# A change to a kernel

A Trainium2 kernel in raw Bass. Each change is traced through the code before it is run; then its result is given, and at the end why.

## The inputs

The reference program's inputs, by name, type and shape:

~~~text
x: float32 [8, 128, 128]
ctx_1024: float32 [8, 128, 128]
mask_Bx1xSxS2_if1: int32 [8, 1, 128, 128]
mask_BxSx1_ff1: float32 [8, 128, 1]
L0_xattn_Wv: float32 [128, 128]
L0_xattn_bv: float32 [128]
L0_xattn_Wk: float32 [128, 128]
L0_xattn_bk: float32 [128]
L0_xattn_Wq: float32 [128, 128]
L0_xattn_bq: float32 [128]
L0_xattn_Wo: float32 [128, 128]
L0_xattn_bo: float32 [128]
L0_xattn_rel_emb: float32 [128, 128]
L0_ffn_clip_x: float32 [1]
L0_ffn_clip_down: float32 [1]
L0_ffn_w_gate: float32 [352, 128]
L0_ffn_w_up: float32 [352, 128]
L0_ffn_w_down: float32 [128, 352]
L1_xattn_wq_w: float32 [128, 128]
L1_xattn_wq_b: float32 [128]
L1_xattn_wk_w: float32 [128, 128]
L1_xattn_wk_b: float32 [128]
L1_xattn_wv_w: float32 [128, 128]
L1_xattn_wv_b: float32 [128]
L1_xattn_wo_w: float32 [128, 128]
L1_xattn_wo_b: float32 [128]
L1_ffn_wqkv: float32 [2, 128, 1536]
L1_ffn_q_scale: float32 [2, 64]
L1_ffn_k_scale: float32 [2, 64]
L1_ffn_wo: float32 [2, 512, 128]
L1_ffn_ln_g: float32 [2, 128]
L1_ffn_ln_b: float32 [2, 128]
L1_ffn_w1: float32 [2, 128, 682]
L1_ffn_b1: float32 [2, 682]
L1_ffn_w2: float32 [2, 341, 128]
L1_ffn_b2: float32 [2, 128]
~~~

## The kernel

This version passes the check below. Parts that the changes do not touch are left out, as marked.

~~~python
from contextlib import ExitStack
import numpy as np
import concourse.bass as bass
from concourse import mybir
F32 = mybir.dt.float32
BF16 = mybir.dt.bfloat16
I32 = mybir.dt.int32
I8 = mybir.dt.int8
ALU = mybir.AluOpType
ACT = mybir.ActivationFunctionType
AX = mybir.AxisListType
P = 128
NB = 8
T = NB * P
H, D = 16, 8
G, HG = 2, 8
LH, LD = 8, 64
FT0 = (128, 128, 96)
I0 = sum(FT0)
FT1 = (128, 128, 85)
HID = sum(FT1)
QC = 8
NCH = P // QC
RING = 4
BANKS = 6
LAG = 4
EPS = 1e-5
MASKED = -float(2 ** 66)
BANDED = -float(2 ** 100)
QMAX = 127.0
SOFT = 1.0 / float(np.sqrt(np.float32(D)))
C_IDENT, C_SHIFT, C_BAND, C_ROWMASK, C_ROT, C_BANDX, C_END = 0, 128, 256, 384, 392, 648, 648 + 128
A_WQ, A_WK, A_WV, A_WO, A_BV, A_BO, A_BQK, A_REL, A_AM, A_END = 0, 256, 512, 640, 768, 896, 1024, 1028, 1028 + 512, 1548
B_WQ, B_WK, B_WV, B_WO, B_BV, B_BO, B_BQK, B_END = 0, 128, 256, 384, 512, 640, 768, 770
Q_WG, Q_WU, Q_WD, Q_CLIP, Q_END = 0, 384, 768, 1120, 1122
# ... lines 36 to 46 left out
def second_attention_pack(wq, wk, wv, wo, bq, bk, bv, bo):
    row = lambda b: np.broadcast_to(b, (P, P))
    return np.ascontiguousarray(np.concatenate([wq, wk, wv, wo, row(bv), row(bo), bq[:, None], bk[:, None]], 1))
# ... lines 50 to 69 left out
def build(nc, x_d, ctxT_d, maskT_d, const_d, l0_d, ffn0_d, l1_d, f_d, out_d):
    with ExitStack() as stack:
        def sb(name, shape, dt=F32):
            return stack.enter_context(nc.sbuf_tensor(name, [P, *shape], dt))
        sems = {}
        def sem(name):
            if name not in sems:
                sems[name] = stack.enter_context(nc.semaphore(name))
            return sems[name]
        X = sb("X", [NB, P])
        zv = sb("zv", [D + 1 + 2 * NB * H * (D + 1)])
        Y = sb("Y", [NB, P])
        ctxT = sb("ctxT", [T])
        YT = sb("YT", [T])
# ... lines 84 to 100 left out
        RSIZE = RING * 2 * NB * QC * HG
# ... lines 102 to 108 left out
        PT = sb("PT", [HG * NB * P])
        mneg = sb("mneg", [4, 4], BF16)
        O = sb("O", [NB, P])
        OT = sb("OT", [NB, P])
# ... lines 113 to 151 left out
        def view(base, at, *shape):
            size = int(np.prod(shape))
            names = "abcd"[:len(shape)]
            v = base[:, at:at + size]
            return v if len(shape) == 1 else v.rearrange(f"p ({' '.join(names)}) -> p {' '.join(names)}",
                                                         **dict(zip(names, shape)))
        Z = view(zv[:, :], 0, NB, P)
        VP0 = zv[:, :]
        ps = stack.enter_context(nc.psum_tensor("ps", [P, 8, 512], F32))
# ... lines 161 to 170 left out
        HG_ = view(big, 4096, 3, T)
        gelu = view(big, 7168, 4, 256)
        blkf = blk[:, :, :, :, :].rearrange("p a b c d -> p (a b c d)").bitcast(F32)
        OA = full[:, 3, :].rearrange("p (j c) -> p j c", j=2)
        OU = full[:, 3, 0:512].rearrange("p (j c) -> p j c", j=2)
        PA = (view(blkf, 4096, HG, NB, P), view(big, 0, HG, NB, P))
        VPAD = view(blkf, 0, D + 1 + 2 * NB * H * (D + 1))
        kblk = view(blkf, 4096, HG, NB, P)
        R = view(blkf, 0, 2, T)
        SQ = view(blkf, 4096, T)
        T2 = view(blkf, 5120, T)
        QT = view(blkf, 6144, 2, 4, P)
        KT = view(blkf, 7168, 2, 4, P)
        VL = view(blkf, 9216, 3, LH, LD)
        LOT = full[:, 0, 0:512].rearrange("p (a b) -> p a b", a=4)
        hT = full[:, 1, :].rearrange("p (n t) -> p n t", n=NB)
        def one_query_twice(c):
            g, q = c // NCH, (c % NCH) * QC
            src = (part, part1)[g][:, :, :].rearrange("p b (n t o) -> p (b n) t o", n=NB, o=1)
            return src[:, :, q:q + QC, :].to_broadcast([P, 2 * NB, QC, 2])
# ... lines 191 to 215 left out
        def _(pe):
            mm, tr = nc.tensor.matmul, nc.tensor.transpose
            def add(out, l, r, start=False):
                return mm(out, l, r, start=start, stop=False, skip_group_check=True)
            def transpose_norm(k, lo=0, hi=NB):
                for n in range(lo, hi):
                    pe.wait_ge(sem("y"), NB * k + n + 1)
                    i = tr(ps[:, 6 + n // 4, (n % 4) * P:(n % 4 + 1) * P], Y[:, n, :], ident)
                    if n % 4 == 3:
                        i.then_inc(sem("yT_ps"), 1)
            def project(wx, w, src, g, which):
                for c in range(2):
                    i = mm(ps[:, 2 * which + c, :], wx[:, w + P * g:w + P * (g + 1)],
                           src[:, 512 * c:512 * (c + 1)], start=True, stop=True)
                i.then_inc(sem("proj_ps"), 1)
            def second_keys(c):
                i = mm(ps[:, c, :], w_x1[:, B_WK:B_WK + P], ctxT[:, 512 * c:512 * (c + 1)], start=True, stop=True)
                if c == 1:
                    i.then_inc(sem("proj_ps"), 1)
            def values(c, bank, w):
                for n in range(4 * c, 4 * c + 4):
                    i = mm(ps[:, bank, (n % 4) * P:(n % 4 + 1) * P], ctxT[:, P * n:P * (n + 1)],
                           w, start=(n % 4 == 0), stop=True, skip_group_check=True)
                i.then_inc(sem("v_ps"), 1)
            def turn_first_o(h):
                pe.wait_ge(sem("o_norm"), 3 + h)
                for n in range(4 * h, 4 * h + 4):
                    i = tr(ps[:, h, (n % 4) * P:(n % 4 + 1) * P], O[:, n, :], ident)
                i.then_inc(sem("oT_ps"), 1)
            def project_first_o(h):
                pe.wait_ge(sem("oT"), 1 + h)
                for n in range(4 * h, 4 * h + 4):
                    i = mm(ps[:, 2 + h, (n % 4) * P:(n % 4 + 1) * P], OT[:, n, :], w_x[:, A_WO:A_WO + P],
                           start=(n % 4 == 0), stop=True, skip_group_check=True)
                i.then_inc(sem("wo_ps"), 1)
            def turn_second_o(h):
                pe.wait_ge(sem("o_norm"), 8 + 4 * h)
                if h == 1:
                    pe.wait_ge(sem("zT"), 1)
                for n in range(4 * h, 4 * h + 4):
                    i = tr(ps[:, 7, (n % 4) * P:(n % 4 + 1) * P], O[:, n, :], ident)
                i.then_inc(sem("oT_ps"), 1)
            def project_second_o(h):
                pe.wait_ge(sem("oT"), 3 + h)
                for n in range(4 * h, 4 * h + 4):
                    i = mm(ps[:, 7, (n % 4) * P:(n % 4 + 1) * P], OT[:, n, :], w_x1[:, B_WO:B_WO + P],
                           start=(n % 4 == 0), stop=True, skip_group_check=True)
                i.then_inc(sem("wo_ps"), 1)
# ... lines 264 to 300 left out
            def turn_last_chunk(c):
                pe.wait_ge(sem("st_copied"), c + 1)
                pe.wait_ge(sem("expd"), c - 4)
                for j in range(4):
                    i = tr(last_turned[:, P * j:P * (j + 1)], St_b[:, c % 4, P * j:P * (j + 1)], ident_b[:, :])
                i.then_inc(sem("last_turned"), 1)
            def shift_chunk(c):
                pe.wait_ge(sem("chunk_max"), c + 1)
                for j in range(4):
                    i = add(ps[:, c % BANKS, P * j:P * (j + 1)],
                            mneg[:, c % 4, j:j + 1].to_broadcast([P, P]), negid_b[:, :])
                i.then_inc(sem("shifted"), 1)
# ... lines 313 to 327 left out
            def turn_outputs_back(g, c):
                pe.wait_ge(sem("oa_taken"), 2 * g + c + 1)
                for k in range(4):
                    i = tr(ps[:, 6 + c, P * k:P * (k + 1)], OA[:, c, P * k:P * (k + 1)], ident)
                i.then_inc(sem("oa_back"), 1)
# ... lines 333 to 373 left out
            def unread(n, bank):
                for k in range(n):
                    mm(ps[:, bank, :], ident_b[:, :], rel3[:, 0, :, :].rearrange("p g c -> p (g c)"), start=True, stop=True)
            def spread_max(k):
                pe.wait_ge(sem("pmax"), k + 1)
                mm(ps[:, 5, 0:P], pmax[:, k:k + 1].to_broadcast([P, P]), ident, start=True, stop=True).then_inc(sem("spread"), 1)
# ... lines 380 to 414 left out
            def turn_rows1(h):
                for n in range(4 * h, 4 * h + 4):
                    pe.wait_ge(sem("y"), 2 * NB + n + 1)
                    i = tr(ps[:, 6 + h, (n % 4) * P:(n % 4 + 1) * P], Y[:, n, :], ident)
                i.then_inc(sem("yT_ps"), 1)
            def queries1(h):
                pe.wait_ge(sem("yT"), 5 + h)
                mm(ps[:, (4, 7)[h], :], w_x1[:, B_WQ:B_WQ + P], YT[:, 512 * h:512 * (h + 1)], start=True, stop=True)\
                    .then_inc(sem("proj_ps"), 1)
# ... lines 424 to 438 left out
            def turn1(u):
                pe.wait_ge(sem("exp1"), u + 1)
                for c in range(2):
                    if u >= 1:
                        pe.wait_ge(sem("pt1"), 2 * (u - 1) + c + 1)
                    for j in range(4):
                        i = tr(ps[:, 4 + c, P * j:P * (j + 1)], S1[:, u % 2, P * (4 * c + j):P * (4 * c + j + 1)], ident)
                    i.then_inc(sem("turned1"), 1)
# ... lines 447 to 470 left out
            def turn_first_z():
                pe.wait_ge(sem("res_added"), 5)
                for n in range(4):
                    pe.wait_ge(sem("z_in"), n + 1)
                    i = tr(ps[:, 7, n * P:(n + 1) * P], Z[:, n, :], ident)
                i.then_inc(sem("zT_ps"), 1)
            def turn_second_z():
                pe.wait_ge(sem("lexp"), 4)
                for n in range(4, NB):
                    pe.wait_ge(sem("z_in"), n + 1)
                    i = tr(ps[:, 4, (n % 4) * P:(n % 4 + 1) * P], Z[:, n, :], ident)
                i.then_inc(sem("zT_ps"), 1)
            def turn_next_z(i, q):
                j = q % 4
                pe.wait_ge(sem("z_down"), q + 1)
                pe.wait_ge(sem("lexp"), 2 * i + 2)
                for n in range(2):
                    t = tr(ps[:, 4, P * n:P * (n + 1)], Z[:, 2 * j + n, :], ident)
                t.then_inc(sem("zT_ps"), 1)
# ... lines 490 to 516 left out
            def score_band(i):
                if i >= 1:
                    pe.wait_ge(sem("lexp"), 2 * i)
                for c in range(2):
                    for s in range(2):
                        d, r = 64 * s, 64 * ((s + c) % 2)
                        add(ps[d:d + 64, 3 + c, :], ident_b[r:r + 64, r:r + 64],
                            band_b[r:r + 64, c, :].rearrange("p (o k) -> p o k", o=1).to_broadcast([64, 4, P]), start=True)
            def score(i):
                score_band(i)
                score_heads(i)
            def score_heads(i):
                pe.wait_ge(sem("kT"), i + 1)
                for h in range(LH):
                    d, j = 64 * (h % 2), h // 2
                    m = add(ps[:, 3 + h % 2, P * j:P * (j + 1)], QT[d:d + 64, i % 2, j, :], KT[d:d + 64, i % 2, j, :])
                m.then_inc(sem("lscores"), 1)
# ... lines 534 to 543 left out
            def turn_p_half(i, c):
                if i + 1 < 2 * NB:
                    pe.wait_ge(sem("kT"), i + 2)
                pe.wait_ge(sem("p_norm"), 2 * i + c + 1)
                for j in range(4):
                    t = tr(ps[:, 5 + c, P * j:P * (j + 1)], S1[:, i % 2, P * (4 * c + j):P * (4 * c + j + 1)], ident)
                t.then_inc(sem("pT_ps"), 1)
            def turn_p(i):
                turn_p_half(i, 0)
                turn_p_half(i, 1)
# ... lines 554 to 562 left out
            def shift_tokens(i, q):
                j = q % 4
                pe.wait_ge(sem("z"), 2 * q + 2)
                pe.wait_ge(sem("lexp"), 2 * i + 1 if i < 2 * NB else 4 * NB)
                if i >= 2 * NB:
                    pe.wait_ge(sem("yT"), 6 + q)
                mm(ps[:, 3, 0:P].rearrange("p (n e) -> p n e", n=2), const[:, C_SHIFT:C_SHIFT + P],
                   Z[:, 2 * j:2 * j + 2, 64:128], start=True, stop=True).then_inc(sem("shift_ps"), 1)
            def turn_norm(i, q):
                j = q % 4
                pe.wait_ge(sem("lexp"), 2 * i + 1 if i < 2 * NB else 4 * NB)
                for n in range(2):
                    pe.wait_ge(sem("y"), 3 * NB + 2 * q + n + 1)
                    t = tr(ps[:, 3, P * n:P * (n + 1)], Y[:, 2 * j + n, :], ident)
                t.then_inc(sem("yT_ps"), 1)
            def hidden_third(q, t, first):
                l, j = divmod(q, 4)
                r = FT1[t]
                for m in range(2):
                    x = mm(ps[0:r, first + t, 256 * m:256 * (m + 1)],
                           w_f[:, l, F_W1 + HID * m + P * t:F_W1 + HID * m + P * t + r],
                           YT[:, 256 * j:256 * (j + 1)], start=(m == 0), stop=True, skip_group_check=True)
                x.then_inc(sem("w1_ps"), 1)
            def hidden_wait(i, q):
                pe.wait_ge(sem("yT"), 7 + q)
                pe.wait_ge(sem("rotated"), min(i + 3, 2 * NB))
                pe.wait_ge(sem("qkv_read"), min(i + 3, 2 * NB))
                if hidden_done[0]:
                    pe.wait_ge(sem("ghid"), 3 * hidden_done[0])
                hidden_done[0] += 1
            def last_hidden():
                pe.wait_ge(sem("yT"), 14)
                pe.wait_ge(sem("loT"), 2 * NB)
                for t in range(3):
                    hidden_third(7, t, 4)
# ... lines 598 to 606 left out
            def down(i, q):
                l, j = divmod(q, 4)
                pe.wait_ge(sem("ghid"), 3 * q + 3)
                pe.wait_ge(sem("z"), min(i - 1, 2 * NB))
                if i > 2 * NB:
                    pe.wait_ge(sem("result"), q - 4)
# ... lines 613 to 681 left out
                    pe.wait_ge(sem("halves"), 1)
# ... lines 683 to 698 left out
                    pe.wait_ge(sem("halves"), q + 2)
# ... lines 700 to 708 left out
            def quarter_hidden_tile(i):
# ... lines 710 to 717 left out
                pe.wait_ge(sem("yT"), 7 + q)
                pe.wait_ge(sem("qkv_read"), min(i + 3, 2 * NB))
                if hidden_done[0]:
                    pe.wait_ge(sem("ghid"), 3 * hidden_done[0])
# ... lines 722 to 739 left out
            pe.wait_ge(sem("halves"), 7)
# ... lines 741 to 747 left out
            pe.wait_ge(sem("halves"), 8)
# ... lines 749 to 754 left out
        def _(dve):
            v = nc.vector
            done = [0]
            def step(i):
                i.then_inc(sem("dve_steps"), 1)
                done[0] += 1
            def settle():
                dve.wait_ge(sem("dve_steps"), done[0])
            def norm(k, src, dst, name, lo=0, hi=NB):
                moments(k, src, lo, hi)
                normalise(k, src, dst, name, lo, hi)
            step(v.memset(mv[:, :, 2:3], EPS))
            settle()
            def moments(k, src, lo, hi):
                for n in range(lo, hi):
                    step(v.bn_stats(stats[:, n, :], src[:, n, :]))
                settle()
                for n in range(lo, hi):
                    step(v.bn_aggr(mv[:, n, 0:2], stats[:, n, :]))
                settle()
                v.tensor_reduce(ve[:, lo:hi], mv[:, lo:hi, 1:3], AX.X, ALU.add).then_inc(sem("ln_var"), 1)
            def normalise(k, src, dst, name, lo, hi):
                dve.wait_ge(sem("ln_var"), k + 1)
                dve.wait_ge(sem("ln_root"), k + 1)
                newton(ve[:, lo:hi], r0[:, lo:hi], nt[:, :, lo:hi], rstd[:, lo:hi])
                for n in range(lo, hi):
                    v.tensor_scalar(dst[:, n, :], src[:, n, :], mv[:, n, 0:1], rstd[:, n:n + 1],
                                    ALU.subtract, ALU.mult).then_inc(sem(name), 1)
# ... lines 783 to 855 left out
            def add_projection(a, c):
                dve.wait_ge(sem("bias_added"), a + 1)
                dve.wait_ge(sem("wo_ps"), 2 * a + c + 1)
                x = X[:, 4 * c:4 * c + 4, :]
                v.tensor_tensor(x, ps[:, (2 + c, 7)[a], :].rearrange("p (n e) -> p n e", n=4), x, ALU.add)\
                    .then_inc(sem("res_added"), 1)
                dve.wait_ge(sem("res_added"), 4 * a + c + 1)
            def quantise(src, inv, tmp, out, name):
                step(v.tensor_scalar(tmp, src, inv, None, ALU.mult))
                settle()
                v.tensor_copy(out, tmp).then_inc(sem(name), 1)
# ... lines 867 to 950 left out
                    split_query_step(c - 2)
                if c in (6, 8, 10):
                    settle()
                    split_key_step((c - 6) // 2)
                if c == NCH + 1:
                    dve.wait_ge(sem("clip_exp"), 1)
                    step(v.tensor_scalar(sig[:, :], clipe[:, :], 1.0, None, ALU.add))
                    settle()
                    step(v.reciprocal(sig[:, :], sig[:, :]))
                if c in (18, 19, 20, 21, 22, 24, 25):
                    quantise_weight((18, 19, 20, 21, 22, 24, 25).index(c))
            divide(0, 1)
            divide(1, 0)
            divide(1, 1)
            add_projection(0, 0)
            moments(1, X, 0, 4)
            add_projection(0, 1)
            normalise(1, X, Y, "y", 0, 4)
            def largest_row(c):
                dve.wait_ge(sem("y"), NB + 4 * c + 4)
                step(v.tensor_reduce(ymax[:, c:c + 1], Y[:, 4 * c:4 * c + 4, :], AX.XY, ALU.max, apply_absolute_value=True))
            moments(2, X, 4, NB)
            largest_row(0)
            normalise(2, X, Y, "y", 4, NB)
            largest_row(1)
            settle()
            v.tensor_tensor(pmax[:, 0:1], ymax[:, 0:1], ymax[:, 1:2], ALU.max).then_inc(sem("pmax"), 1)
            def activation_scale(k):
                dve.wait_ge(sem("spread"), k + 1)
                step(v.tensor_reduce(gmax[:, k:k + 1], ps[:, 5, 0:P], AX.X, ALU.max))
                settle()
                step(v.tensor_scalar(asc[:, k:k + 1], gmax[:, k:k + 1], sig[:, k:k + 1], 1.0 / QMAX, ALU.mult, ALU.mult))
                settle()
                step(v.reciprocal(ainv[:, k:k + 1], asc[:, k:k + 1]))
                settle()
            activation_scale(0)
            for c in range(2):
                dve.wait_ge(sem("yT"), 3 + c)
                v.tensor_scalar(int8[:, c, :], YT[:, 512 * c:512 * (c + 1)], ainv[:, 0:1], None, ALU.mult).then_inc(sem("x_int8"), 1)
            dve.wait_ge(sem("x_int8"), 2)
            v.tensor_copy(xq[:, 512:1024], int8[:, 1, :]).then_inc(sem("xq_last"), 1)
            v.tensor_scalar(gusc[:, :], wsc[:, 0:6], asc[:, 0:1], None, ALU.mult).then_inc(sem("gu_scale"), 1)
            dve.wait_ge(sem("gu_scale"), 1)
            for u in range(6):
                c, t, r = u // 3, u % 3, FT0[u % 3]
                h = HID0[0:r, t, 512 * c:512 * (c + 1)]
                dve.wait_ge(sem("silu"), u + 1)
                v.scalar_tensor_tensor(h, ps[0:r, 2 * (u % 2) + 1, :], gusc[0:r, 3 + t:4 + t], silu[0:r, u % 2, :],
                                       ALU.mult, ALU.mult).then_inc(sem("hid"), 1)
                dve.wait_ge(sem("hid"), u + 1)
                step(v.tensor_reduce(hmax[0:r, u:u + 1], h, AX.X, ALU.max, apply_absolute_value=True))
            settle()
            v.tensor_reduce(pmax[:, 1:2], hmax[:, :], AX.X, ALU.max).then_inc(sem("pmax"), 1)
            activation_scale(1)
            for c in range(2):
                for t, r in enumerate(FT0):
                    v.tensor_scalar(int8[0:r, 3 * c + t, :], HID0[0:r, t, 512 * c:512 * (c + 1)], ainv[0:r, 1:2], None, ALU.mult)\
                        .then_inc(sem("h_int8"), 1)
                if c == 0:
                    dve.wait_ge(sem("h_int8"), 3)
                    v.tensor_copy(hq[0:r, 2, 0:512], int8[0:r, 2, :]).then_inc(sem("hq_last"), 1)
            def add_feed_forward(c):
                dve.wait_ge(sem("down_ps"), c + 1)
                t = St[:, c, :].rearrange("p (n e) -> p n e", n=4)
                x = X[:, 4 * c:4 * c + 4, :]
                step(v.scalar_tensor_tensor(t, ps[:, 6 + c, :].rearrange("p (n e) -> p n e", n=4), asc[:, 1:2],
                                            sdrow[:, :].rearrange("p (o e) -> p o e", o=1).to_broadcast([P, 4, P]),
                                            ALU.mult, ALU.mult))
                settle()
                v.tensor_tensor(x, t, x, ALU.add).then_inc(sem("res_added"), 1)
                dve.wait_ge(sem("res_added"), 3 + c)
            dve.wait_ge(sem("rows_ones"), 1)
            add_feed_forward(0)
            moments(3, X, 0, 4)
            take_values(1, 0)
            normalise(3, X, Y, "y", 0, 4)
            add_feed_forward(1)
            moments(4, X, 4, NB)
            take_values(1, 1)
            dve.wait_ge(sem("ln_var"), 5)
            dve.wait_ge(sem("ln_root"), 5)
            newton(ve[:, 4:NB], r0[:, 4:NB], nt[:, :, 4:NB], rstd[:, 4:NB], "rows_scaled")
            def divide_batch(n):
                dve.wait_ge(sem("o_back"), n + 1)
                o = ps[:, 7, 0:2 * P].rearrange("p (x c) -> p x c", c=32)[:, :, 0:2 * (D + 1)]                    .rearrange("p x (k c) -> p x k c", k=2)
                r = rec[:, 2 * (n % 2):2 * (n % 2) + 2, :].rearrange("p x (j k) -> p (x j) k", k=2)
                step(v.reciprocal(r, o[:, :, :, D]))
                settle()
                v.tensor_tensor(O[:, n, :].rearrange("p (k x d) -> p x k d", k=2, d=D), o[:, :, :, 0:D],
                                r.rearrange("p x (k o) -> p x k o", o=1).to_broadcast([P, H // 2, 2, D]),
                                ALU.mult).then_inc(sem("o_norm"), 1)
            for u in range(G * NB):
                s = ps[:, 2 * (u % 2):2 * (u % 2) + 2, :].rearrange("p b (h k) -> p (b h) k", k=P)
                dve.wait_ge(sem("scores1"), u + 1)
                step(v.tensor_reduce(m1[:, u % 2, :], s, AX.X, ALU.max))
                if u == 12:
                    add_projection(1, 0)
                    moments(5, X, 0, 4)
                settle()
                if u >= 2:
                    dve.wait_ge(sem("turned1"), 2 * (u - 1))
                v.tensor_tensor(S1[:, u % 2, :].rearrange("p (h k) -> p h k", h=HG), s,
                                m1[:, u % 2, :].rearrange("p (h o) -> p h o", o=1).to_broadcast([P, HG, P]),
                                ALU.subtract).then_inc(sem("less_max"), 1)
                if u in (5, 7, 9):
                    divide_batch((u - 5) // 2)
                elif u == 10:
                    divide_batch(3)
                elif u == 12:
                    normalise(5, X, Z, "z_in", 0, 4)
            heads = lambda t: t.rearrange("p (s h j) -> p s h j", s=2, h=LH)
            def rotate(i):
                l = i // NB
                dve.wait_ge(sem("squared"), i + 1)
                u = ps[:, 0:2, :].rearrange("p s (h j) -> p s h j", h=LH)
                tab = tabs[:, l, :, :, :].rearrange("p c s (o j) -> p c s o j", o=1)
                if i == 0:
                    dve.wait_ge(sem("tables"), 1)
                if i >= 2:
                    dve.wait_ge(sem("qkT_ps"), i - 1)
                if i >= 1:
                    dve.wait_ge(sem("pair_sum"), i)
                step(v.tensor_tensor(heads(R[:, i % 2, :]), u, tab[:, 0].to_broadcast([P, 2, LH, LD]), ALU.mult))
                t2 = heads(T2)
                step(v.tensor_tensor(t2[:, :, :, 0:32], u[:, :, :, 32:64],
                                     tab[:, 1, :, :, 0:32].to_broadcast([P, 2, LH, 32]), ALU.mult))
                v.tensor_tensor(t2[:, :, :, 32:64], u[:, :, :, 0:32],
                                tab[:, 1, :, :, 32:64].to_broadcast([P, 2, LH, 32]), ALU.mult)\
                    .then_inc(sem("rotated"), 1)
            def sum_squares(i):
                dve.wait_ge(sem("squared"), i + 1)
                step(v.tensor_reduce(ss_floor[:, :, 0], SQ.rearrange("p (h j) -> p h j", j=LD), AX.X, ALU.add))
                settle()
                v.tensor_reduce(ss[:, :], ss_floor[:, :, :], AX.X, ALU.max).then_inc(sem("ss"), 1)
            def unit_norm(i):
                dve.wait_ge(sem("root"), i + 1)
                dve.wait_ge(sem("pair_sum"), i + 1)
                newton(ss[:, :], lr0[:, :], lnt, lr[:, :])
                r = R[:, i % 2, :].rearrange("p (h j) -> p h j", j=LD)
                v.tensor_tensor(r, r, lr[:, :].rearrange("p (h o) -> p h o", o=1).to_broadcast([P, 2 * LH, LD]),
                                ALU.mult).then_inc(sem("rope"), 1)
            def largest(i):
                dve.wait_ge(sem("lscores"), i + 1)
                if i >= 2:
                    dve.wait_ge(sem("lexp"), 2 * (i - 1))
                v.tensor_reduce(lneg[:, i % 2, :], ps[:, 3:5, :].rearrange("p b (h k) -> p (b h) k", k=P),
                                AX.X, ALU.max, negate=True).then_inc(sem("lmax"), 1)
            def add_output(i):
                n = i % NB
                dve.wait_ge(sem("lwo_ps"), i + 1)
                if i >= NB:
                    dve.wait_ge(sem("z_down"), n // 2 + 1)
                v.tensor_tensor(Z[:, n, :], ps[:, 7, 0:P], Z[:, n, :], ALU.add).then_inc(sem("z"), 1)
            def normalise_p(i, c):
                dve.wait_ge(sem("lexp"), 2 * i + c + 1)
                r = lrec[:, 4 * c:4 * c + 4]
                step(v.reciprocal(r, lsum[:, i % 2, 4 * c:4 * c + 4]))
                settle()
                p = S1[:, i % 2, 512 * c:512 * (c + 1)].rearrange("p (h k) -> p h k", h=4)
                v.tensor_tensor(p, p, r.rearrange("p (h o) -> p h o", o=1).to_broadcast([P, 4, P]), ALU.mult)\
                    .then_inc(sem("p_norm"), 1)
            def gate_third(q, t):
                l, j = divmod(q, 4)
                r = FT1[t]
                dve.wait_ge(sem("gelu"), 3 * q + t + 1)
                v.scalar_tensor_tensor(HG_[0:r, t, 256 * j:256 * (j + 1)], ps[0:r, t + 4 * (q == 7), 0:256],
                                       w_f[0:r, l, F_B1 + t:F_B1 + t + 1], gelu[0:r, (3 * q + t) % 4, :],
                                       ALU.add, ALU.mult).then_inc(sem("ghid"), 1)
            def gate(q):
                for t in range(3):
                    gate_third(q, t)
            def add_down(q):
                j = q % 4
                dve.wait_ge(sem("z_bias"), q + 1)
                dve.wait_ge(sem("w2_ps"), q + 1)
                z = Z[:, 2 * j:2 * j + 2, :]
                v.tensor_tensor(z, ps[:, 7, 0:256].rearrange("p (n e) -> p n e", n=2), z, ALU.add)\
                    .then_inc(sem("z_down") if q < 4 else sem("result"), 1)
            def quarter_moments(q):
                dve.wait_ge(sem("halves"), q + 1)
                moments(7 + q, O, 2 * (q % 4), 2 * (q % 4) + 2)
            def quarter_rows(q):
                normalise(7 + q, O, Y, "y", 2 * (q % 4), 2 * (q % 4) + 2)
            rotate(0)
            sum_squares(0)
            divide_batch(4)
            unit_norm(0)
            divide_batch(5)
            rotate(1)
            sum_squares(1)
            largest(0)
            divide_batch(6)
            unit_norm(1)
            for i in range(4):
                if i >= 1:
                    largest(i)
                if i == 0:
                    divide_batch(7)
                if i >= 1:
                    unit_norm(i + 1)
                if i == 1:
                    normalise(6, X, Z, "z_in", 4, NB)
                normalise_p(i, 0)
                normalise_p(i, 1)
                rotate(i + 2)
                sum_squares(i + 2)
                if i == 0:
                    add_projection(1, 1)
                    moments(6, X, 4, NB)
                if i >= 1:
                    add_output(i - 1)
                if i == 3:
                    quarter_moments(0)
            for i in range(4, 2 * NB, 2):
                largest(i)
                unit_norm(i + 1)
                quarter_rows((i - 4) // 2)
                if i + 2 < 2 * NB:
                    rotate(i + 2)
                normalise_p(i, 0)
                normalise_p(i, 1)
                if i + 2 < 2 * NB:
                    sum_squares(i + 2)
                add_output(i - 1)
                if i + 2 == 2 * NB:
                    break
                i, q = i + 1, (i - 4) // 2
                for t in range(3):
                    gate_third(q, t)
                largest(i)
                unit_norm(i + 1)
                normalise_p(i, 0)
                normalise_p(i, 1)
                add_down(q)
                rotate(i + 2)
                quarter_moments(q + 1)
                sum_squares(i + 2)
                add_output(i - 1)
            largest(2 * NB - 1)
            normalise_p(2 * NB - 1, 0)
            normalise_p(2 * NB - 1, 1)
            quarter_moments(6)
            add_output(2 * NB - 2)
            quarter_rows(6)
            add_output(2 * NB - 1)
            gate(5)
            quarter_moments(7)
            quarter_rows(7)
            add_down(5)
            gate(6)
            gate(7)
            add_down(6)
            add_down(7)
        @block.scalar
        def _(act):
            a = nc.scalar.activation
            done = [0]
            def step(i):
                i.then_inc(sem("act_steps"), 1)
                done[0] += 1
            def settle():
                act.wait_ge(sem("act_steps"), done[0])
            def root(x, tmp, out, name):
                step(a(tmp, x, ACT.Ln))
                settle()
                a(out, tmp, ACT.Exp, scale=-0.5).then_inc(sem(name), 1)
            def norm_root(k):
                if k == 0:
                    lo, hi = 0, NB
                elif k < 7:
                    lo, hi = 4 - 4 * (k % 2), 8 - 4 * (k % 2)
                else:
                    lo, hi = 2 * ((k - 7) % 4), 2 * ((k - 7) % 4) + 2
                act.wait_ge(sem("ln_var"), k + 1)
                root(ve[:, lo:hi], lnv[:, lo:hi], r0[:, lo:hi], "ln_root")
            def take_projection(k, w, slot, bank, bias, first=None):
                act.wait_ge(sem("proj_ps"), k + 1)
                src = ps[:, bank:bank + 2, :].rearrange("p b c -> p (b c)")
                if first is not None:
                    step(a(first, src, ACT.Identity, bias=w[:, bias:bias + 1]))
                a(full[:, slot, :], src, ACT.Identity, bias=w[:, bias:bias + 1]).then_inc(sem("proj"), 1)
            def take_norm(k, c, scale=1.0, bias=0.0):
                act.wait_ge(sem("yT_ps"), 2 * k + c + 1)
                a(YT[:, 512 * c:512 * (c + 1)], ps[:, 6 + c, :], ACT.Identity, bias=bias, scale=scale)\
                    .then_inc(sem("yT"), 1)
            def take_output(k, c):
                act.wait_ge(sem("oT_ps"), 2 * k + c + 1)
                a(OT[:, 4 * c:4 * c + 4, :], ps[:, (c, 7)[k], :].rearrange("p (n e) -> p n e", n=4), ACT.Copy)\
                    .then_inc(sem("oT"), 1)
            roots = "natural_log_exp_and_others"
            nc.scalar.preload_act_table_set(roots)
            norm_root(0)
            act.wait_ge(sem("l0_in"), 16)
            act.wait_ge(sem("rel_cast"), 1)
            a(relX[0:64], relU[0:64], ACT.Copy).then_inc(sem("lower"), 1)
            act.wait_ge(sem("proj_ps"), 1)
            a(stU[:, 0, :], ps[:, 0:2, :].rearrange("p b c -> p (b c)"), ACT.Identity,
              bias=w_x[:, A_BQK + 2:A_BQK + 3]).then_inc(sem("proj"), 1)
            take_norm(0, 0)
            take_norm(0, 1)
            act.wait_ge(sem("proj_ps"), 2)
            a(high_b, ps[:, 2:4, :].rearrange("p b c -> p (b c)"), ACT.Identity,
              bias=w_x[:, A_BQK:A_BQK + 1]).then_inc(sem("proj"), 1)
            act.wait_ge(sem("proj"), 2)
            a(part[64:128, 1, :], high_b[64:128, :], ACT.Copy).then_inc(sem("query_high"), 1)
            a(stX[0:64, 0, :], stU[0:64, 0, :], ACT.Copy).then_inc(sem("lower"), 1)
            take_projection(2, w_x, 1, 4, A_BQK + 3, stU[:, 1, :])
            take_projection(3, w_x, 3, 2, A_BQK + 1)
            def take_outputs(g, c):
                act.wait_ge(sem("o_ps"), 2 * g + c + 1)
                a(OA[:, c, :], ps[:, 6 + c, :], ACT.Copy).then_inc(sem("oa_taken"), 1)
            def set_pairs(c):
                if c == NCH:
                    act.wait_ge(sem("query_split"), 2)
                if c >= RING:
                    act.wait_ge(sem("ring"), c - RING + 1)
                a(pairs[:, c % RING], one_query_twice(c), ACT.Copy).then_inc(sem("pairs"), 1)
            act.wait_ge(sem("query_high"), 1)
            act.wait_ge(sem("ring"), 1)
            set_pairs(RING - 1)
            for i in range(G * NCH + LAG):
                if i == 8:
                    act.wait_ge(sem("ffn0_in"), 16)
                    a(clipe[:, :], w_f0[:, Q_CLIP:Q_CLIP + 2], ACT.Exp, scale=-1.0).then_inc(sem("clip_exp"), 1)
                if i < G * NCH:
                    act.wait_ge(sem("scores"), i + 1)
                    if i >= 4:
                        act.wait_ge(sem(f"chunk_back{i % 4}"), 16 * (i // 4))
                    a(St_b[:, i % 4, :], ps[:, i % BANKS, :], ACT.Copy).then_inc(sem("st_copied"), 1)
                if i == 1:
                    act.wait_ge(sem("proj"), 4)
                    a(high_b, full[:, 3, :], ACT.Copy).then_inc(sem("query_cast"), 1)
                if i == 2:
                    a(stX[0:64, 1, :], stU[0:64, 1, :], ACT.Copy).then_inc(sem("lower"), 1)
                if i == 6:
                    act.wait_ge(sem("query_low"), 1)
                    a(part1[0:64, 0, :], high_b[0:64, :], ACT.Copy).then_inc(sem("query_split"), 1)
                if i == 7:
                    a(part1[64:128, 1, :], high_b[64:128, :], ACT.Copy).then_inc(sem("query_split"), 1)
                if i + RING < G * NCH:
                    set_pairs(i + RING)
                if i >= LAG:
                    c, q = i - LAG, (i - LAG) % NCH * QC
                    act.wait_ge(sem("shifted"), c + 1)
                    a(PA[c // NCH][:, :, :, q:q + QC], ps[:, c % BANKS, :].rearrange("p (n q h) -> p h n q", q=QC, n=NB),
                      ACT.Exp, scale=SOFT).then_inc(sem("expd"), 1)
                if i == 25:
                    take_outputs(0, 0)
            take_outputs(0, 1)
            take_outputs(1, 0)
            take_outputs(1, 1)
            take_output(0, 0)
            take_output(0, 1)
            act.wait_ge(sem("wqT_ps"), 1)
            for m in range(2):
                a(wqT[:, m, :], ps[:, 4, 192 * m:192 * m + I0 // 2].bitcast(BF16), ACT.Copy).then_inc(sem("wqT"), 1)
            norm_root(1)
            act.wait_ge(sem("wqT_ps"), 2)
            for t, r in enumerate(FT0):
                a(wdT[0:r, t, :], ps[0:r, 5, 64 * t:64 * (t + 1)].bitcast(BF16), ACT.Copy).then_inc(sem("wqT"), 1)
            a(sdrow[:, :], ps[:, 5, 192:192 + P], ACT.Copy).then_inc(sem("wqT"), 1)
# ... lines 1312 to 1327 left out
                for t, r in enumerate(FT0[0:2 + c]):
                    act.wait_ge(sem("h_int8"), 3 * c + t + 1)
                    a(hq[0:r, t, 512 * c:512 * (c + 1)], int8[0:r, 3 * c + t, :], ACT.Copy).then_inc(sem("hq"), 1)
            def take_rows1(c):
                act.wait_ge(sem("yT_ps"), 5 + c)
                a(YT[:, 512 * c:512 * (c + 1)], ps[:, 6 + c, :], ACT.Identity, bias=0.0, scale=1.0).then_inc(sem("yT"), 1)
            def take_queries1(c):
                act.wait_ge(sem("proj_ps"), 6 + c)
                a(full[:, 2, 512 * c:512 * (c + 1)], ps[:, (4, 7)[c], :], ACT.Identity, bias=w_x1[:, B_BQK:B_BQK + 1])\
                    .then_inc(sem("proj"), 1)
            norm_root(3)
            take_rows1(0)
            take_queries1(0)
            norm_root(4)
            def take_turned_z(h):
                act.wait_ge(sem("zT_ps"), h + 1)
                z = ps[:, (7, 4)[h], :].rearrange("p (n t) -> p n t", n=4)
                step(a(hT[0:64, 4 * h:4 * h + 4, :], z[0:64], ACT.Copy))
                a(hT[64:128, 4 * h:4 * h + 4, 1:P], z[64:128, :, 0:P - 1], ACT.Copy).then_inc(sem("zT"), 1)
            def take_next_z(q):
                j = q % 4
                act.wait_ge(sem("zT_ps"), 3 + q)
                z = ps[:, 4, 0:256].rearrange("p (n t) -> p n t", n=2)
                step(a(hT[0:64, 2 * j:2 * j + 2, :], z[0:64], ACT.Copy))
                a(hT[64:128, 2 * j:2 * j + 2, 1:P], z[64:128, :, 0:P - 1], ACT.Copy).then_inc(sem("zT"), 1)
            def square(i):
                act.wait_ge(sem("qk_ps"), i + 1)
                if i >= 1:
                    act.wait_ge(sem("ss"), i)
                a(SQ, ps[:, 0:2, :].rearrange("p b c -> p (b c)"), ACT.Square).then_inc(sem("squared"), 1)
            def take_v(i):
                act.wait_ge(sem("v_tile_ps"), i + 1)
                if i >= 3:
                    act.wait_ge(sem("lo_ps"), i - 2)
                a(VL[:, i % 3, :, 0:LD], ps[:, 2, :].rearrange("p (h d) -> p h d", h=LH), ACT.Copy)\
                    .then_inc(sem("qkv_read"), 1)
            def head_root(i):
                act.wait_ge(sem("ss"), i + 1)
                root(ss[:, :], lss[:, :], lr0[:, :], "root")
            def take_turned_o(i):
                act.wait_ge(sem("lo_ps"), i + 1)
                if i >= 1:
                    act.wait_ge(sem("lwo_ps"), i)
                a(LOT, ps[:, 5, :].rearrange("p (j t) -> p j t", j=4), ACT.Copy).then_inc(sem("loT"), 1)
            def take_turned_qk(i):
                act.wait_ge(sem("qkT_ps"), i + 1)
                if i >= 2:
                    act.wait_ge(sem("lscores"), i - 1)
                step(a(QT[:, i % 2, :, :], ps[:, 5, :].rearrange("p (j t) -> p j t", j=4), ACT.Copy))
                a(KT[:, i % 2, :, :], ps[:, 6, :].rearrange("p (j k) -> p j k", j=4), ACT.Copy).then_inc(sem("kT"), 1)
            def exponential_half(i, c):
                act.wait_ge(sem("lmax"), i + 1)
                if i >= 2:
                    act.wait_ge(sem("pT_ps"), 2 * (i - 1))
                for j in range(4):
                    k = 4 * c + j
                    e = a(S1[:, i % 2, P * k:P * (k + 1)], ps[:, 3 + c, P * j:P * (j + 1)], ACT.Exp,
                          bias=lneg[:, i % 2, k:k + 1], accum_out=lsum[:, i % 2, k:k + 1])
                e.then_inc(sem("lexp"), 1)
            def exponential(i):
                exponential_half(i, 0)
                exponential_half(i, 1)
            def take_turned_half(i, c):
                act.wait_ge(sem("pT_ps"), 2 * i + c + 1)
                if i >= 2:
                    act.wait_ge(sem("lo_ps"), i - 1)
                a(P1[:, i % 2, 512 * c:512 * (c + 1)], ps[:, 5 + c, :], ACT.Copy).then_inc(sem("p_turned"), 1)
            def take_turned_p(i):
                take_turned_half(i, 0)
                take_turned_half(i, 1)
            def take_lower_half(q):
                j = q % 4
                act.wait_ge(sem("z"), 2 * q + 2)
                step(a(O[:, 2 * j:2 * j + 2, 0:64], Z[:, 2 * j:2 * j + 2, 0:64], ACT.Copy))
            def take_shifted_half(q):
                j = q % 4
                settle()
                act.wait_ge(sem("shift_ps"), q + 1)
                a(O[:, 2 * j:2 * j + 2, 64:128], ps[:, 3, 0:P].rearrange("p (n e) -> p n e", n=2), ACT.Copy)\
                    .then_inc(sem("halves"), 1)
            def take_quarter_norm(q):
                l, j = divmod(q, 4)
                act.wait_ge(sem("yT_ps"), 7 + q)
                a(YT[:, 256 * j:256 * (j + 1)], ps[:, 3, 0:256], ACT.Identity, bias=w_f[:, l, F_LN + 1:F_LN + 2],
                  scale=w_f[:, l, F_LN:F_LN + 1]).then_inc(sem("yT"), 1)
            def take_gelu_third(q, t):
                l, r, u = q // 4, FT1[t], 3 * q + t
                act.wait_ge(sem("w1_ps"), 3 * q + ((2, 3, 1)[t] if q < 6 else t + 1))
                if u >= 4:
                    act.wait_ge(sem("ghid"), u - 3)
                a(gelu[0:r, u % 4, :], ps[0:r, t + 4 * (q == 7), 256:512], ACT.Gelu,
                  bias=w_f[0:r, l, F_B1 + 3 + t:F_B1 + 4 + t]).then_inc(sem("gelu"), 1)
            def take_gelu(q):
                for t in range(3):
                    take_gelu_third(q, t)
            def take_batch(n):
                act.wait_ge(sem("weighed1"), 2 * n + 2)
                if n >= 2:
                    act.wait_ge(sem("o_back"), n - 1)
                a(OU[:, n % 2, :], ps[:, 6, 0:2 * P], ACT.Copy).then_inc(sem("o_taken"), 1)
            U = G * NB
            for u in range(U + 1):
                if u >= 1:
                    w = u - 1
                    for c in range(2):
                        act.wait_ge(sem("turned1"), 2 * w + c + 1)
                        if w >= 2:
                            act.wait_ge(sem("weighed1"), w - 1)
                        a(P1[:, w % 2, 512 * c:512 * (c + 1)], ps[:, 4 + c, :], ACT.Copy).then_inc(sem("pt1"), 1)
                if u == 11:
                    take_output(1, 0)
                if u == 12:
                    norm_root(5)
                if u == 14:
                    act.wait_ge(sem("h_zeroed"), 1)
                    take_turned_z(0)
                if u == 15:
                    act.wait_ge(sem("scores1"), G * NB)
                    square(0)
                if u < U:
                    act.wait_ge(sem("less_max"), u + 1)
                    a(S1[:, u % 2, :], S1[:, u % 2, :], ACT.Exp, scale=SOFT).then_inc(sem("exp1"), 1)
                if u == 1:
                    take_rows1(1)
                if u == 3:
                    take_queries1(1)
                if u >= 3 and u % 2 == 1:
                    take_batch((u - 3) // 2)
                if u == 16:
                    take_v(0)
            head_root(0)
            square(1)
            take_v(1)
            take_batch(7)
            take_turned_qk(0)
            head_root(1)
            for i in range(4):
                if i >= 1:
                    take_turned_o(i - 1)
                if i == 1:
                    norm_root(6)
                exponential(i)
                square(i + 2)
                take_turned_qk(i + 1)
                if i == 0:
                    take_output(1, 1)
                if i == 1:
                    take_turned_z(1)
                if i == 3:
                    take_lower_half(0)
                    take_shifted_half(0)
                take_v(i + 2)
                take_turned_p(i)
                head_root(i + 2)
                if i == 3:
                    norm_root(7)
            for i in range(4, 2 * NB, 2):
                q, more = (i - 4) // 2, i + 2 < 2 * NB
                take_turned_o(i - 1)
                exponential_half(i, 0)
                if more:
                    square(i + 2)
                    take_v(i + 2)
                take_quarter_norm(q)
                exponential_half(i, 1)
                take_turned_qk(i + 1)
                if not more:
                    break
                nc.scalar.preload_act_table(ACT.Gelu)
                take_turned_half(i, 0)
                take_gelu_third(q, 0)
                take_turned_half(i, 1)
                take_gelu_third(q, 1)
                take_gelu_third(q, 2)
                nc.scalar.preload_act_table_set(roots)
                head_root(i + 2)
                i = i + 1
                exponential(i)
                square(i + 2)
                take_turned_o(i - 1)
                take_lower_half(q + 1)
                take_shifted_half(q + 1)
                if q < 4:
                    take_next_z(q)
                take_turned_qk(i + 1)
                take_v(i + 2)
                take_turned_p(i)
                norm_root(8 + q)
                head_root(i + 2)
            take_turned_p(2 * NB - 2)
            exponential_half(2 * NB - 1, 0)
            take_turned_o(2 * NB - 2)
            exponential_half(2 * NB - 1, 1)
            take_lower_half(6)
            take_shifted_half(6)
            take_turned_p(2 * NB - 1)
            norm_root(13)
            take_turned_o(2 * NB - 1)
            nc.scalar.preload_act_table(ACT.Gelu)
            take_gelu(5)
            take_quarter_norm(6)
            take_lower_half(7)
            take_shifted_half(7)
            nc.scalar.preload_act_table_set(roots)
            norm_root(14)
            nc.scalar.preload_act_table(ACT.Gelu)
            take_quarter_norm(7)
            take_gelu(6)
            take_gelu(7)
        @block.gpsimd
        def _(pool):
            g_ = nc.gpsimd
            row = lambda t: t.rearrange("p (o e) -> p o e", o=1).to_broadcast([P, NB, P])
            g_.memset(VP0, 0.0).then_inc(sem("values_zeroed"), 1)
            pool.wait_ge(sem("values_zeroed"), 1)
            g_.memset(VP0[:, D + 1:].rearrange("p (r c) -> p r c", c=2 * (D + 1))[:, :, D:D + 1], 1.0)\
                .then_inc(sem("value_ones"), 1)
            def add_bias(k, bo, y):
                pool.wait_ge(sem("y"), y)
                g_.tensor_tensor(X[:, :, :], X[:, :, :], row(bo), ALU.add).then_inc(sem("bias_added"), 1)
            pool.wait_ge(sem("l0_in"), 16)
            pool.wait_ge(sem("scores"), NCH + 2)
            add_bias(0, w_x[:, A_BO:A_BO + P], NB)
            pool.wait_ge(sem("expd"), G * NCH)
            g_.memset(VPAD, 0.0).then_inc(sem("rows_zeroed"), 1)
            pool.wait_ge(sem("rows_zeroed"), 1)
            g_.memset(VPAD[:, D + 1:].rearrange("p (r c) -> p r c", c=2 * (D + 1))[:, :, D:D + 1], 1.0)\
                .then_inc(sem("rows_ones"), 1)
            pool.wait_ge(sem("proj"), 5)
            pool.wait_ge(sem("gu_scale"), 1)
            for h in range(HG):
                g_.tensor_scalar(kblk[:, h, :, :], full[:, 0, :].rearrange("p (n t) -> p n t", n=NB),
                                 const[:, C_ROWMASK + h:C_ROWMASK + h + 1], 1.0, ALU.mult, ALU.mult)\
                    .then_inc(sem("key_blocks"), 1)
            pool.wait_ge(sem("rows_scaled"), 1)
            for n in range(4, NB):
                g_.tensor_scalar(Y[:, n, :], X[:, n, :], mv[:, n, 0:1], rstd[:, n:n + 1], ALU.subtract, ALU.mult)\
                    .then_inc(sem("y"), 1)
            pool.wait_ge(sem("l1_in"), 16)
            add_bias(1, w_x1[:, B_BO:B_BO + P], 3 * NB)
            pool.wait_ge(sem("bias_added"), 2)
            g_.memset(hT[64:128, :, 0:1], 0.0).then_inc(sem("h_zeroed"), 1)
            pool.wait_ge(sem("h_zeroed"), 1)
            pool.wait_ge(sem("f_in"), 32)
            pool.wait_ge(sem("const_in"), 16)
            rot = const[:, C_ROT:C_ROT + 256].rearrange("p (s c j) -> p c s j", s=2, c=2)
            for l in range(2):
                sc = w_f[:, l, F_SC:F_SC + P].rearrange("p (s j) -> p s j", s=2)
                g_.tensor_tensor(tabs[:, l, 0, :, :], rot[:, 0], sc, ALU.mult).then_inc(sem("pool_steps"), 1)
                for k in (0, 32):
                    i = g_.tensor_tensor(tabs[:, l, 1, :, k:k + 32], rot[:, 1, :, k:k + 32], sc[:, :, 32 - k:64 - k], ALU.mult)
                    i.then_inc(sem("tables") if l == 1 and k == 32 else sem("pool_steps"), 1)
            bias_row = lambda t: t.rearrange("p (o e) -> p o e", o=1).to_broadcast([P, 2, P])
            def sum_pairs(i):
                pool.wait_ge(sem("rotated"), i + 1)
                if i >= 6 and i % 2 == 0:
                    pool.wait_ge(sem("p_norm"), 2 * (i - 2) + 2)
                g_.tensor_tensor(R[:, i % 2, :], R[:, i % 2, :], T2, ALU.add).then_inc(sem("pair_sum"), 1)
            for i in range(4):
                sum_pairs(i)
            for q in range(8):
                for i in range(4 + 2 * q, min(6 + 2 * q, 2 * NB)):
                    sum_pairs(i)
                l, j = divmod(q, 4)
                z, x = Z[:, 2 * j:2 * j + 2, :], X[:, 2 * j:2 * j + 2, :]
                pool.wait_ge(sem("halves"), q + 1)
                i = g_.tensor_tensor(z, z, bias_row(w_f[:, l, F_B2:F_B2 + P]), ALU.add)
                if l == 1:
                    i.then_inc(sem("z_bias1"), 1)
                    pool.wait_ge(sem("z_bias1"), j + 1)
                    i = g_.tensor_tensor(z, z, x, ALU.add)
                i.then_inc(sem("z_bias"), 1)
def kernel(**inputs):
    import concourse.bacc as bacc
    from concourse.bass_utils import run_bass_kernel_spmd
    i = {k: np.asarray(v) for k, v in inputs.items()}
    c = np.ascontiguousarray
    l0 = cross_attention_pack(
        *(i["L0_xattn_" + k] for k in ("Wq", "Wk", "Wv", "Wo", "bq", "bk", "bv", "bo", "rel_emb")),
        am=i["mask_BxSx1_ff1"][:, :, 0].T)
    l1 = second_attention_pack(
        *(i[f"L1_xattn_w{k}_w"].T for k in "qkvo"), *(i[f"L1_xattn_w{k}_b"] for k in "qkvo"))
    tiles = lambda w, n: np.pad(w, ((0, P * n - w.shape[0]), (0, 0))).reshape(n, P, -1).transpose(1, 0, 2).reshape(P, -1)
    ffn0 = c(np.concatenate([tiles(i["L0_ffn_w_gate"], 3), tiles(i["L0_ffn_w_up"], 3), i["L0_ffn_w_down"],
                             np.broadcast_to(np.stack([i["L0_ffn_clip_x"][0], i["L0_ffn_clip_down"][0]]), (P, 2))], 1))
    f = []
    for l in range(2):
        p = {k: i["L1_ffn_" + k][l] for k in ("wqkv", "q_scale", "k_scale", "wo", "ln_g", "ln_b", "w1", "b1", "w2", "b2")}
        f.append(np.concatenate([
            p["wqkv"], tiles(p["wo"], 4), p["w1"], tiles(p["w2"], 3),
            tiles(p["b1"][:HID, None], 3), tiles(p["b1"][HID:, None], 3), np.broadcast_to(p["b2"], (P, P)),
            p["ln_g"][:, None], p["ln_b"][:, None],
            np.broadcast_to(np.concatenate([p["q_scale"], p["k_scale"]]), (P, P))], 1))
    arrays = {
        "x": c(i["x"].transpose(1, 0, 2)), "ctxT": c(i["ctx_1024"].transpose(2, 0, 1).reshape(P, T)),
        "maskT": c(i["mask_Bx1xSxS2_if1"][:, 0].transpose(2, 0, 1).reshape(P, T)),
        "const": constants(), "l0": l0, "ffn0": ffn0, "l1": l1, "f": c(np.stack(f)),
    }
    nc = bacc.Bacc("TRN2", target_bir_lowering=False, num_devices=1)
    args = [nc.dram_tensor(f"{k}_dram", a.shape, mybir.dt.from_np(a.dtype), kind="ExternalInput").ap()
            for k, a in arrays.items()]
    out = nc.dram_tensor("out_dram", (P, NB, P), F32, kind="ExternalOutput").ap()
    build(nc, *args, out)
    r = run_bass_kernel_spmd(nc, [{f"{k}_dram": a for k, a in arrays.items()}], core_ids=[0])
    return c(np.asarray(r.results[0]["out_dram"]).transpose(1, 0, 2))
~~~

## The check

Each version is built for the chip and then run in the instruction-level simulator with its race detector on. The run must end, and the outputs must be finite and agree with the reference within bounds. A version can fail by a data race, a semaphore race, a deadlock, NaN or inf, wrong values, a read of memory that it has not written, or a refusal by the build. The simulator fills memory that was never written with NaN and refuses most reads of bytes that still belong to an earlier tile.

## Change 1, to the kernel above

~~~diff
--- before.py
+++ after.py
@@ -1128,6 +1128,8 @@
                     .then_inc(sem("z_down") if q < 4 else sem("result"), 1)
             def quarter_moments(q):
                 dve.wait_ge(sem("halves"), q + 1)
+                if 1 <= q <= 5:
+                    dve.wait_ge(sem("low_half"), q)
                 moments(7 + q, O, 2 * (q % 4), 2 * (q % 4) + 2)
             def quarter_rows(q):
                 normalise(7 + q, O, Y, "y", 2 * (q % 4), 2 * (q % 4) + 2)
@@ -1505,7 +1507,6 @@
                 exponential(i)
                 square(i + 2)
                 take_turned_o(i - 1)
-                take_lower_half(q + 1)
                 take_shifted_half(q + 1)
                 if q < 4:
                     take_next_z(q)
@@ -1583,11 +1584,19 @@
                 if i >= 6 and i % 2 == 0:
                     pool.wait_ge(sem("p_norm"), 2 * (i - 2) + 2)
                 g_.tensor_tensor(R[:, i % 2, :], R[:, i % 2, :], T2, ALU.add).then_inc(sem("pair_sum"), 1)
-            for i in range(4):
+            def take_lower_half(q):
+                j = q % 4
+                pool.wait_ge(sem("z"), 2 * q + 2)
+                g_.tensor_copy(O[:, 2 * j:2 * j + 2, 0:64], Z[:, 2 * j:2 * j + 2, 0:64]).then_inc(sem("low_half"), 1)
+            for i in range(6):
                 sum_pairs(i)
             for q in range(8):
-                for i in range(4 + 2 * q, min(6 + 2 * q, 2 * NB)):
-                    sum_pairs(i)
+                if 1 <= q <= 5:
+                    i = 2 + 2 * q
+                    sum_pairs(i + 2)
+                    take_lower_half(q)
+                    sum_pairs(i + 3)
+                    pool.wait_ge(sem("low_half"), q)
                 l, j = divmod(q, 4)
                 z, x = Z[:, 2 * j:2 * j + 2, :], X[:, 2 * j:2 * j + 2, :]
                 pool.wait_ge(sem("halves"), q + 1)
~~~

### Trace

1. The diff, hunk by hunk.
 - DVE `quarter_moments(q)`: for q in 1..5 it adds `dve.wait_ge(sem("low_half"), q)` before reading `O`.
 - ACT odd body: it loses `take_lower_half(q + 1)`, and with it a wait on `z`, a copy `Z`→`O[..., 0:64]` and one `act_steps` increment.
 - Pool: a new `take_lower_half(q)` waits on `z`, copies, and increments the new semaphore `low_half`. `range(4)` becomes `range(6)`. The q loop issues two sums with the copy between them for q 1..5, then waits on `low_half`. No PSUM bank, shape or buffer is added.

2. Are all quarters still copied exactly once? The ACT loop has i = 4,6,8,10,12,14 with q = 0..5, and i = 14 breaks. The removed line therefore ran with arguments 1..5. Quarters 0, 6 and 7 keep their ACT calls. Pool covers 1..5, so the set is complete.

3. Is every `sum_pairs` still issued once and in order? Before: 0..3, then 4,5 at q=0, 6,7 at q=1, up to 14,15 at q=5. Now `range(6)` gives 0..5. At q=1, i=4 and the calls are 6 and 7; at q=3, i=8 gives 10 and 11; at q=5, i=12 gives 14 and 15. Pair sums 0..15 are unchanged, and 4 and 5 still precede the q=0 `halves` wait. The `i` later rebound to an instruction is assigned afresh before the next use.

4. Counts of `low_half`. Each copy adds 1, so quarter 1 gives 1 and quarter 5 gives 5. DVE waits for q at quarter q, and Pool waits for q too. Only Pool increments it, in queue order with a self wait each time, so no other increment can meet a wait. DVE's quarters 0, 6 and 7 skip it; their ACT copies are stepped, and `take_shifted_half` calls `settle()` before incrementing `halves`.

5. Can Pool's copy and DVE wait for each other? Take q=1. DVE at i=4 runs `rotate(6)`, `normalise_p(4, ...)` (p_norm = 10) and `add_output(3)` (z = 4). Pool's `sum_pairs(6)` needs rotated 7 and p_norm 2*4+2 = 10; the copy needs z 4. All of these precede the i=5 body, in which `quarter_moments(1)` waits for low_half 1. `unit_norm(6)` and `rotate(7)` in that body need pair_sum 7, which `sum_pairs(6)` gives ahead of the copy.
 Middle, q=3: the copy needs z 8, from `add_output(7)` at i=8; low_half 3 is wanted at i=9. `sum_pairs(10)` needs p_norm 18, from i=8.
 Last, q=5: z 12 comes from `add_output(11)` at i=12; low_half 5 is wanted at i=13. `sum_pairs(14)` needs rotated 15, from `rotate(14)` at i=12.

6. Does the copy hold up `sum_pairs(5 + 2q)` too long? At q=1 that is sum 7, needed by `unit_norm(7)` and `rotate(8)` in the i=6 body. The copy's z 4 was reached at i=4. For q=5, sum 15 is wanted by `unit_norm(15)` at i=14, after z 12 at i=12. While Pool waits for z, DVE goes through `add_output(2q+1)`, which waits on `lwo_ps`. PE's `project_o` is left out, but `rope` for tile 2q+5 is issued on DVE only after that `add_output`, so the held pair sum cannot have been needed for it in the passing order either.
 Pool's preceding `halves` wait in iteration q-1 stands where it stood. No cycle appears.

7. Does Pool read finished `Z`? `Z[:, 2j:2j+2, :]` is written by `add_output(2q)` and `add_output(2q+1)`, each incrementing `z`; the wait is 2q+2. At q=4, j=0, z 10 means `add_output(8)` and `add_output(9)` are done, and `add_output(8)` had waited for `z_down` 1. The data is the intended layer-1 row.

8. Can `Z` be overwritten during the copy? The next writer is Pool's own bias add, in place. The Trainium skill's GPSIMD reference says consecutive Pool instructions are no barrier between cores. `pool.wait_ge(sem("low_half"), q)` stands before the bias add. DVE's `add_down(q)` waits for `z_bias` q+1, issued after that. Closed for both engines.

9. Can the copy overwrite `O` still being read? For q=1..3 the old contents are attention outputs. PE's `turn_second_o` reads them, `wo_ps` follows it on PE through `oT`, and DVE's `add_projection(1, c)` waits on `wo_ps` before z 4, 6 or 8. The latest, `add_projection(1, 1)`, is in DVE's i=0 body, while the first copy needs `add_output(3)` from i=4.
 For q=4, `O[:, 0:2]` was read by `quarter_moments(0)` and `quarter_rows(0)` at i=3 and i=4; z 10 comes from i=10. For q=5, `quarter_rows(1)` is at i=6 and z 12 comes at i=12. The skill states VectorE is strict FIFO, and those `y` increments have also been consumed by PE for later work. At q=4 the older writer is ACT's quarter 0, ordered by Pool's earlier `halves` waits.

10. Is the other half of `O` affected? ACT writes columns 64:128, Pool 0:64, so the byte ranges are disjoint. DVE reads both after `halves` q+1 and `low_half` q. `quarter_rows(q)` follows `quarter_moments(q)` on DVE, so it inherits both waits.

11. What does ACT lose with the wait on `z`? `take_shifted_half` waits for `shift_ps` q+1, and PE's `shift_tokens` waits for `z` 2q+2 first. That gives the same order before ACT writes `O[..., 64:128]`. `settle()` now awaits the most recent earlier stepped instruction, and `done` is counted at build, so the value is reachable. `take_next_z` waits on `zT_ps`, `head_root` on `ss`, `norm_root` on `ln_var`, and `exponential` on `lmax`; each has its own wait.

12. Does another reader of `halves` rely on the low copy? PE's printed waits are `halves` 1, q+2, 7 and 8, with some neighbours left out. PE's printed uses in this part are bank 3 and `Y`. Bank 3 is read by the shifted copy, which still increments `halves`; `Y` is guarded by `y`, behind `low_half`. ACT's quarter 6 writes `O[:, 4:6]`, whose low half was last written by Pool's quarter 2; z 14 follows DVE's `low_half` 2 wait.

13. Legality: the copy is fp32 SBUF to SBUF, 128 partitions, 2×64 elements per partition. The skill lists `tensor_copy` among GPSIMD operations; there is no PSUM operand. One semaphore is added, and the printed names lie short of the 256 on the core, of which some are reserved.

14. Weighing: no fault was found. The riskiest new access is Pool's read of `Z` before its own in-place bias add, closed by `pool.wait_ge(sem("low_half"), q)`; beside it stands DVE's read of `O`, closed by `dve.wait_ge(sem("low_half"), q)`. The values are identical copies. The forecast is a pass, with residual doubt in left-out PE lines.

Verdict before the run: it passes the check (chance of passing: 90 in 100).

### Result

The version passed the check.

## Why change 1 passed

A near version failed with a data race:

~~~text
RaceCondition: Single-core race (core 0)
WRITE(zv) without proper synchronization with prior op READ(zv) which is Pool instruction #39, but this WRITE is only synchronized with Pool instructions through #38.
Prior Instruction I-6782 :  PL TensorCopy wait:S[z]>=4 out=[dt.float32@O_set+256:[[1024, 128], [128, 2], [1, 64]]] in=[dt.float32@zv_set+256:[[2313, 128], [128, 2], [1, 64]]]  update:S[low_half]++1
Current Instruction I-6786 :  PL TensorTensor wait:S[halves]>=2 out=[dt.float32@zv_set+256:[[2313, 128], [1, 256]]] in=[dt.float32@zv_set+256:[[2313, 128], [1, 256]], dt.float32@w_f_set+3120:[[6756, 128], [0, 2], [1, 128]]] op=AluOpType.add  update:S[z_bias]++1
~~~

From that version to this one:

~~~diff
--- before.py
+++ after.py
@@ -1597,4 +1597,5 @@
                     take_lower_half(q)
                     sum_pairs(i + 3)
+                    pool.wait_ge(sem("low_half"), q)
                 l, j = divmod(q, 4)
                 z, x = Z[:, 2 * j:2 * j + 2, :], X[:, 2 * j:2 * j + 2, :]
~~~

The easiest place to break was Pool's copy `g_.tensor_copy(O[...], Z[...])`, followed on the same engine by the in-place `g_.tensor_tensor(z, z, bias_row(...), ALU.add)` on the same quarter of `Z`.

The near version lacked only `pool.wait_ge(sem("low_half"), q)`. Its message names that pair for quarter 1: I-6782, the copy reading `zv_set+256` after `S[z]>=4`, and I-6786, the add writing `zv_set+256` after `S[halves]>=2`. The write was ordered only through Pool instruction #38, while the read is #39. The `halves` wait covers ACT's shifted copy and says nothing of Pool's own read. The rule comes from the message: queue order on Pool does not order this write after the read. The GPSIMD page's warning that consecutive Pool instructions are no barrier between Q7 cores concerns partitions that a different core handled; here both instructions cover all 128 partitions from partition 0, so the page does not by itself show this hazard. With the wait, the copy's completion increment comes before the add.

In the passing kernel before the change, ACT made this copy, then ran `settle()` and only afterwards incremented `halves`, so Pool's `halves` wait covered it.

On the other side, `dve.wait_ge(sem("low_half"), q)` orders the copy's write of `O` before `moments`. The `z` waits are met by `add_output(2q+1)`, one body before DVE asks for `low_half`, so no cycle forms. Chip behaviour: not run.

The trace in hindsight. The forecast was right. Step 8 decided it: it named Pool's in-place add after Pool's read of `Z`, and the wait that the near version lacked. Its appeal to the GPSIMD page does not fit this pair, in which each core keeps its own partitions; the message is what shows that the simulator requires the wait. Steps 5 and 6 rightly cleared deadlock; their trips recount correctly.

Step 12 is false in "PE's printed uses in this part are bank 3 and `Y`": `shift_tokens` also reads `Z[:, 2 * j:2 * j + 2, 64:128]`, and `turn_next_z` reads `Z` and writes bank 4. The conclusion survives, since neither reads the low half of `O`.

Step 6 leaned partly on `project_o`, and step 12 on the neighbours of the PE `halves` waits, all left out. The pass settles both doubts for the simulator only.

To carry over. When a copy moves to Pool ahead of an in-place Pool update of its source, check that the update waits for the copy's own completion, since a wait that covered the copy on its old engine no longer does.
